# A change to a kernel

A Trainium2 kernel in raw Bass. Each change is traced through the code before it is run; then its result is given, and at the end why.

## The inputs

From the reference program:

~~~python
kernel_name = 'mk_adj_ffn_d2_adj_r2_713ed9'
~~~

The reference program's inputs, by name, type and shape:

~~~text
x: float32 [2048, 128]
adj: int32 [2048, 2048]
L0_gnn_W_gcn: float32 [127, 127]
L0_gnn_W_att: float32 [128, 128]
L0_gnn_a_att: float32 [256, 1]
L0_ffn_weight: float32 [128, 128]
L0_ffn_bias: float32 [128]
L1_gnn_W: float32 [128, 128]
L1_gnn_a: float32 [256, 1]
L1_ffn_Wq_pk: float32 [128, 1024]
L1_ffn_pk_keys: float32 [2, 128, 8, 64]
L1_ffn_Wq: float32 [128, 1024]
L1_ffn_keys_table: float32 [131072, 128]
L1_ffn_values_table: float32 [131072, 128]
L1_ffn_Wo: float32 [1024, 128]
~~~

## The kernel

This version passes the check below. Parts that the changes do not touch are left out, as marked.

~~~python
from contextlib import ExitStack
import concourse.bass as bass
from concourse import mybir
F32 = mybir.dt.float32
BF16 = mybir.dt.bfloat16
I32 = mybir.dt.int32
U32 = mybir.dt.uint32
ALU = mybir.AluOpType
ACT = mybir.ActivationFunctionType
X = mybir.AxisListType.X
P = 128
N = 2048
T = N // P
D = 128
G = 4
GT = T // G
GC = N // G
HEADS = 8
NKEY = 128
TOPK = 16
DK = D // 2
NKV = NKEY * NKEY
QSCALE = float(D) ** -0.5
LN_EPS = 1e-5
# ... lines 25 to 28 left out
MIN_NORM = 1e-15
LNS_EPS = 1e-8
ALPHA = 0.2
# ... lines 32 to 41 stand in the diff
    def __init__(self):
        self.n = 0
    def one(self):
        self.n += 1
        return 1
def build(nc, x_d, adj_d, wg_d, watt_d, aatt_d, wffn_d, bffn_d, wgat_d, agat_d, wpkq_d, pkk_d, table_d, wo_d, out_d):
    with ExitStack() as ctx:
        def sb(name, shape, dt=F32):
            return ctx.enter_context(nc.sbuf_tensor(name, shape, dt))
        def sem(name):
            return ctx.enter_context(nc.semaphore(name))
        ps = ctx.enter_context(nc.psum_tensor("ps", [P, 8, 512], F32))
        xs = sb("xs", [P, T, D])
        aT = sb("aT", [P, N])
        work = sb("work", [P, 5 * N])
        ring = sb("ring", [P, RING, TOPK, 2 * D])
# ... lines 58 to 64 left out
        hB = work[:, 3 * N:4 * N].rearrange("p (t d) -> p t d", t=T)
        s2b = work[:, 4 * N:5 * N]
        xnf, uf, hBf, xsf = work[:, 0:N], work[:, N:2 * N], work[:, 3 * N:4 * N], xs[:, :, :].rearrange("p t d -> p (t d)")
        maskb = ring[:, :, :, :].rearrange("p r k c -> p (r k c)").bitcast(BF16).rearrange("p (t n) -> p t n", t=T)
        ptg = work[:, 0:N].rearrange("p (s n) -> p s n", s=4)
# ... lines 70 to 76 left out
        ident = sb("ident", [P, P])
# ... lines 78 to 89 left out
        stats = sb("stats", [P, T, 6])
        mv = sb("mv", [P, T, 2])
# ... lines 92 to 98 left out
        rinv = sb("rinv", [P, T])
        wpkq = sb("wpkq", [P, 2 * D])
        keyd = sb("keyd", [P, 2 * NKEY])
        wo = sb("wo", [P, D])
        qpk = sb("qpk", [P, P])
        qT = sb("qT", [P, 8, P])
        sim = sb("sim", [P, 2, 2 * NKEY])
# ... lines 106 to 110 left out
        best = sb("best", [P, 2, TOPK])
# ... lines 112 to 115 left out
        rows = sb("rows", [P, RING, TOPK], U32)
        nbest = sb("nbest", [P, 2])
        wexp = sb("wexp", [P, 2, TOPK])
        wsum = sb("wsum", [P, 2])
        wrec = sb("wrec", [P, 2])
# ... lines 121 to 126 stand in the diff
        nmax = sb("nmax", [P, 2])
        psum_row = sb("psum_row", [P, 4])
        prec = sb("prec", [P, 4])
        oT = sb("oT", [P, P])
        in_x, in_w, in_wg, in_adj = sem("in_x"), sem("in_w"), sem("in_wg"), [sem(f"in_adj{i}") for i in range(3)]
        const_pool = sem("const_pool")
        wg_zero, const_ok, sign_ok = sem("wg_zero"), sem("const_ok"), sem("sign_ok")
        staged_free, dve_done, act_done = sem("staged_free"), sem("dve_done"), sem("act_done")
        to_act, from_act = sem("to_act"), sem("from_act")
        rows_ready, tr_full, tr_sb = sem("rows_ready"), sem("tr_full"), sem("tr_sb")
        mm_full, mm_read, prep_sb = sem("mm_full"), sem("mm_read"), sem("prep_sb")
        abs_ready, sgn_ready, sgn_full, sgn_sb = sem("abs_ready"), sem("sgn_ready"), sem("sgn_full"), sem("sgn_sb")
        t_ready, v_ready, lr_ready = sem("t_ready"), sem("v_ready"), sem("lr_ready")
        p_ready, p_used, pt_full, pt_sb = sem("p_ready"), sem("p_used"), sem("pt_full"), sem("pt_sb")
        hp_full, hp_free = sem("hp_full"), sem("hp_free")
# ... lines 142 to 147 stand in the diff
        gathered = [[sem(f"gathered{i}_{q}") for q in range(QUARTERS)] for i in range(RING)]
        slot_free = sem("slot_free")
        kv_full, kt_full, kt_sb = sem("kv_full"), sem("kt_full"), sem("kt_sb")
        s_full, nmax_full, prob_full = sem("s_full"), sem("nmax_full"), sem("prob_full")
        ot_full, ot_sb, proj_full, bank1_free = sem("ot_full"), sem("ot_sb"), sem("proj_full"), sem("bank1_free")
        out_ready, out_done = sem("out_ready"), sem("out_done")
        block = ctx.enter_context(nc.Block())
        @block.sync
        def _(sp):
            sp.dma_start(xs[:, :, :], x_d.rearrange("(t p) d -> p t d", p=P)).then_inc(in_x, 16)
# ... lines 158 to 161 left out
            def load_head(h):
                sp.dma_start(wpkq[:, :], wpkq_d[h]).then_inc(head_in, 16)
                sp.dma_start(keyd[0:DK, 0:NKEY], pkk_d[h, 0:DK, :]).then_inc(head_in, 16)
                sp.dma_start(keyd[DK:2 * DK, NKEY:2 * NKEY], pkk_d[h, DK:2 * DK, :]).then_inc(head_in, 16)
# ... lines 166 to 211 left out
        def _(dve):
# ... lines 213 to 217 left out
            def ask():
                dve.wait_ge(from_act, 1)
                dve.sem_inc(from_act, -1)
            def layernorm(to_turn=True):
                dve.wait_ge(dve_done, c.n)
                for t in range(T):
                    v.bn_stats(stats[:, t, :], xs[:, t, :]).then_inc(dve_done, c.one())
                dve.wait_ge(dve_done, c.n)
                for t in range(T):
                    v.bn_aggr(mv[:, t, :], stats[:, t, :]).then_inc(dve_done, c.one())
                dve.wait_ge(dve_done, c.n)
                v.tensor_scalar(S[0], mv[:, :, 1], LN_EPS, None, ALU.add).then_inc(to_act, 1)
                ask()
                v.reciprocal(S[2], S[1]).then_inc(dve_done, c.one())
                dve.wait_ge(dve_done, c.n)
                v.tensor_tensor(S[1], S[0], S[2], ALU.mult).then_inc(dve_done, c.one())
                dve.wait_ge(dve_done, c.n)
                v.tensor_tensor(S[1], S[1], S[2], ALU.mult).then_inc(dve_done, c.one())
                dve.wait_ge(dve_done, c.n)
                v.tensor_scalar(S[1], S[1], -0.5, 1.5, ALU.mult, ALU.add).then_inc(dve_done, c.one())
                dve.wait_ge(dve_done, c.n)
                v.tensor_tensor(S[2], S[2], S[1], ALU.mult).then_inc(dve_done, c.one())
                dve.wait_ge(dve_done, c.n)
                for t in range(T):
                    ins = v.tensor_scalar(xn[:, t, :], xs[:, t, :], mv[:, t, 0:1], S[2][:, t:t + 1],
                                         ALU.subtract, ALU.mult)
                    if to_turn and t % GT == GT - 1:
                        ins.then_inc(rows_ready, 1)
                    else:
                        ins.then_inc(dve_done, c.one())
                dve.wait_ge(dve_done, c.n)
# ... lines 249 to 328 left out
            def masked(layer, t):
                if layer == 0:
                    dve.wait_ge(in_adj[t % 3], 16 * (t // 3 + 1))
                    v.tensor_scalar(maskb[:, t, :], staged[:, t % 3, :], 0.0, MASK_FILL, ALU.is_le, ALU.mult).then_inc(dve_done, c.one())
                    dve.wait_ge(dve_done, c.n)
                    dve.sem_inc(staged_free, 1)
                slots = ROW_SLOTS[layer]
                if t >= slots:
                    dve.wait_ge(p_used, 1)
                    dve.sem_inc(p_used, -1)
                v.tensor_tensor_reduce(prow_of(layer, t), s2b[:, :], maskb[:, t, :], 1.0, LOWEST,
                                            ALU.add, ALU.max, mrow[:, t:t + 1]).then_inc(dve_done, c.one())
                if layer == 1 and t > 0:
                    leaky(t - 1)
                dve.wait_ge(dve_done, c.n)
                col = slice(t, t + 1)
                if layer == 0:
                    v.tensor_tensor(mq[:, col], mrow[:, col], s1[:, col], ALU.add).then_inc(dve_done, c.one())
                    dve.wait_ge(dve_done, c.n)
                    v.tensor_tensor(nb[:, col], s1[:, col], mq[:, col], ALU.subtract).then_inc(t_ready, 1)
                else:
                    dve.sem_inc(t_ready, 1)
                    v.tensor_tensor(mq[:, col], mrow[:, col], s1[:, col], ALU.add).then_inc(dve_done, c.one())
                    dve.wait_ge(dve_done, c.n)
# ... lines 353 to 384 stand in the diff
                    v.tensor_scalar(xnf[:, cols], uf[:, cols], 0.0, None, ALU.min).then_inc(to_act, 1)
                for g in range(G):
                    cols = slice(g * GC, (g + 1) * GC)
                    ask()
                    v.scalar_tensor_tensor(hBf[:, cols], xnf[:, cols], -1.0, uf[:, cols], ALU.add, ALU.max).then_inc(dve_done, c.one())
                dve.wait_ge(dve_done, c.n)
            dve.wait_ge(in_w, 16 * 7)
            dve.wait_ge(const_ok, 1)
            for layer in range(2):
                v.tensor_scalar(a2b[:, layer, :], ones[:, :], avec[:, layer, 1:2], None, ALU.mult).then_inc(dve_done, c.one())
            v.scalar_tensor_tensor(wabs[:, :], wffn[:, :], -1.0, wffn[:, :], ALU.mult, ALU.max).then_inc(dve_done, c.one())
            dve.wait_ge(dve_done, c.n)
            v.tensor_scalar(wabs[:, :], wabs[:, :], LNS_EPS, None, ALU.add).then_inc(dve_done, c.one())
# ... lines 398 to 404 stand in the diff
            ask()
            v.tensor_scalar(S[7], S[6], ARC_MIN, None, ALU.max).then_inc(dve_done, c.one())
            v.tensor_scalar(S[10], S[5], MIN_NORM, None, ALU.max).then_inc(dve_done, c.one())
            dve.wait_ge(dve_done, c.n)
            v.tensor_scalar(S[8], S[7], 1.0, None, ALU.subtract).then_inc(dve_done, c.one())
            v.reciprocal(S[11], S[10]).then_inc(dve_done, c.one())
            dve.wait_ge(dve_done, c.n)
            v.scalar_tensor_tensor(S[9], S[7], 1.0, S[8], ALU.add, ALU.mult).then_inc(to_act, 1)
            ask()
            v.tensor_tensor(S[13], S[7], S[12], ALU.add).then_inc(to_act, 1)
            ask()
            v.tensor_tensor(S[15], S[14], S[11], ALU.mult).then_inc(dve_done, c.one())
            dve.wait_ge(dve_done, c.n)
            v.tensor_tensor(xn[:, :, 1:D], hB[:, :, 1:D], bc(S[15], D - 1), ALU.mult).then_inc(to_act, 1)
            ask()
            v.tensor_scalar(hB[:, :, 1:D], xn[:, :, 1:D], 0.5, 0.5, ALU.mult, ALU.add).then_inc(dve_done, c.one())
            dve.wait_ge(dve_done, c.n)
            v.tensor_tensor(u[:, :, 1:D], hB[:, :, 1:D], hB[:, :, 1:D], ALU.mult).then_inc(dve_done, c.one())
            dve.wait_ge(dve_done, c.n)
            v.tensor_reduce(S[3], u[:, :, 1:D], X, ALU.add).then_inc(to_act, 1)
            ask()
            v.tensor_scalar(S[5], S[4], MIN_NORM, None, ALU.max).then_inc(to_act, 1)
            ask()
            v.reciprocal(S[8], S[5]).then_inc(dve_done, c.one())
            v.tensor_tensor(S[9], S[6], S[7], ALU.subtract).then_inc(dve_done, c.one())
# ... lines 430 to 433 left out
            v.tensor_tensor(u[:, :, 1:D], hB[:, :, 1:D], bc(S[10], D - 1), ALU.mult).then_inc(dve_done, c.one())
# ... lines 435 to 437 left out
            v.tensor_scalar(S[14], S[12], 1.0, None, ALU.add).then_inc(to_act, 1)
            v.tensor_tensor(xs[:, :, 1:D], xs[:, :, 1:D], u[:, :, 1:D], ALU.add).then_inc(dve_done, c.one())
            ask()
            v.tensor_tensor(xs[:, :, 0], xs[:, :, 0], S[15], ALU.add).then_inc(dve_done, c.one())
            layernorm()
            for g in range(G):
                dve.wait_ge(xT_sb, 1)
                dve.sem_inc(xT_sb, -1)
                cols = slice(g * GC, (g + 1) * GC)
                v.scalar_tensor_tensor(hT[:, cols], aT[:, cols], -1.0, aT[:, cols], ALU.mult, ALU.max).then_inc(dve_done, c.one())
                dve.wait_ge(dve_done, c.n)
                v.tensor_scalar(hT[:, cols], hT[:, cols], LNS_EPS, None, ALU.add).then_inc(abs_ready, 1)
            for g in range(G):
                dve.wait_ge(sgn_sb, 1)
                dve.sem_inc(sgn_sb, -1)
                cols = slice(g * GC, (g + 1) * GC)
                v.tensor_tensor(xnf[:, cols], ps[:, g, :], uf[:, cols], ALU.mult).then_inc(dve_done, c.one())
                dve.wait_ge(dve_done, c.n)
                v.tensor_tensor(xn[:, g * GT:(g + 1) * GT, :], xn[:, g * GT:(g + 1) * GT, :],
                                     bffn[:, :].unsqueeze(1).to_broadcast([P, GT, D]), ALU.add).then_inc(dve_done, c.one())
                dve.wait_ge(dve_done, c.n)
# ... lines 459 to 468 stand in the diff
                s = t % 2
                dve.wait_ge(sim_sb, 1)
                dve.sem_inc(sim_sb, -1)
                dve.sem_inc(sim_free, 1)
                v.max(half[:, 0, 0, 0:8], sim[:, s, 0:NKEY])
                v.max(half[:, 1, 0, 0:8], sim[:, s, NKEY:2 * NKEY]).then_inc(dve_done, c.one())
            def find_replace(t):
                s = t % 2
                for p in range(2):
                    one = sim[:, s, p * NKEY:(p + 1) * NKEY]
                    v.match_replace(simr[:, p, :], half[:, p, 0, 0:8], one, LOWEST)
                    v.max_index(pos[:, p, 0:8], half[:, p, 0, 0:8], one)
            def find_second(t):
                for p in range(2):
                    v.max(half[:, p, 0, 8:16], simr[:, p, :])
            def find_index(t):
                for p in range(2):
                    v.max_index(pos[:, p, 8:16], half[:, p, 0, 8:16], simr[:, p, :])
            def find_rows(t):
                v.tensor_copy(half[:, 0, 1, :], pos[:, 0, :])
                v.tensor_scalar(half[:, 1, 1, :], pos[:, 1, :], float(NKEY), hoff[:, 0:1], ALU.mult, ALU.add)
            def find_pairs(t):
# ... lines 491 to 497 left out
            def find_best(t):
                v.tensor_copy(cand_ps, cand[:, 1, :])
                v.max(best[:, t % 2, 0:8], cand[:, 0, :])
            def find_best_replace(t):
# ... lines 502 to 504 left out
            def find_best_second(t):
# ... lines 506 to 521 left out
            def weigh_1(t):
                dve.wait_ge(wexp_ready, 1)
                dve.sem_inc(wexp_ready, -1)
                v.reciprocal(wrec[:, t % 2:t % 2 + 1], wsum[:, t % 2:t % 2 + 1])
            def weigh_2(t):
                v.tensor_scalar(wgt[:, t % 4, :], wexp[:, t % 2, :], wrec[:, t % 2:t % 2 + 1], None, ALU.mult)
            def sum_rows(t, k):
                row, w = ring[:, t % RING, k, :], wgt[:, t % 4, k:k + 1]
# ... lines 530 to 532 left out
                return v.scalar_tensor_tensor(a, row, w, a, ALU.mult, ALU.add)
# ... lines 534 to 543 left out
            def add_out_2(t):
                if t == T - 1:
                    dve.sem_inc(wo_used, 1)
                v.scalar_tensor_tensor(xs[:, t, :], ps[:, 1, P:2 * P], prec[:, t % 4:t % 4 + 1], xs[:, t, :],
                                       ALU.mult, ALU.add).then_inc(bank1_free, 1)
            def add_sums(t):
                v.tensor_tensor(kv[:, t, :], acc[:, t % 2, :], acc_ps, ALU.add).then_inc(kv_full, 1)
            def landed(h, t, q):
                dve.wait_ge(gathered[t % RING][q], h * (16 * QK * (T // RING)) + 16 * QK * (t // RING + 1))
# ... lines 553 to 565 stand in the diff
                    f(t)
                    settle()
                look_up_5(t)
            def step(h, t, first, last):
                a = (t + AHEAD) % T
                find = not (last and t >= T - AHEAD)
                prev = not (first and t == 0)
                out = not (first and t < 2)
                weigh = not (last and t >= T - AHEAD + 1)
                if t == T - AHEAD and find:
                    v.tensor_scalar(hoff[:, :], hoff[:, :], float(NKV), None, ALU.add)
# ... lines 577 to 579 left out
                if find:
                    find_replace(a)
                if out:
                    add_out_1((t - 2) % T)
                if t == 1:
                    add_sums(0)
                    v.drain()
                if last and t == T - 1:
# ... lines 588 to 628 left out
                if find:
                    find_best_second(a)
                sum_pair(t, 14)
                settle()
                dve.sem_inc(slot_free, 1)
# ... lines 634 to 637 left out
                if t > 0:
                    add_sums(t)
                    if not find:
                        v.drain()
# ... lines 642 to 647 left out
                    look_up_4(a)
                    settle()
                    look_up_5(a)
# ... lines 651 to 665 stand in the diff
            for t in range(T):
                step(0, t, True, False)
            settle()
# ... lines 669 to 680 left out
            v.drain()
            add_out_2(T - 2)
            add_out_1(T - 1)
            v.drain()
            v.scalar_tensor_tensor(xs[:, T - 1, :], ps[:, 1, P:2 * P], prec[:, 3:4], xs[:, T - 1, :],
                                   ALU.mult, ALU.add).then_inc(out_ready, 1)
        @block.scalar
        def _(act):
# ... lines 689 to 699 left out
            def answer(out, in_, func, scale=1.0):
                act.wait_ge(to_act, 1)
                act.sem_inc(to_act, -1)
                s.activation(out, in_, func, scale=scale).then_inc(from_act, 1)
            def turned(reader):
                for g in range(G):
                    act.wait_ge(tr_full, 1)
                    act.sem_inc(tr_full, -1)
                    s.activation(aT[:, g * GC:(g + 1) * GC], ps[:, g, :], ACT.Copy).then_inc(reader, 1)
# ... lines 709 to 720 left out
            turned(tr_sb)
            act.wait_ge(in_w, 16 * 7)
            s.activation(wsgn[:, :], wffn[:, :], ACT.Sign).then_inc(sign_ok, 1)
            def prepare():
                for g in range(G):
                    act.wait_ge(hT_full, 1)
                    act.sem_inc(hT_full, -1)
                    s.activation(hT[:, g * GC:(g + 1) * GC], ps[:, g, :], ACT.Copy).then_inc(hT_sb, 1)
            def attend(layer):
                def turned_probs(n):
                    act.wait_ge(pt_full, 1)
                    act.sem_inc(pt_full, -1)
                    s.activation(ptg[:, n % 3, :], ps[:, TURN_BANKS[n % 3], :], ACT.Copy).then_inc(pt_sb, 1)
                def add_s1(t):
                    act.wait_ge(t_ready, 1)
                    act.sem_inc(t_ready, -1)
                    row = prow_of(1, t)
                    s.activation(row, row, ACT.Identity, bias=s1[:, t:t + 1]).then_inc(v_ready, 1)
                def probs(t):
                    row = prow_of(layer, t)
                    if layer == 0:
                        act.wait_ge(t_ready, 1)
                        act.sem_inc(t_ready, -1)
                    else:
                        act.wait_ge(lr_ready, 1)
# ... lines 746 to 751 stand in the diff
                probs(0)
                if layer == 1:
# ... lines 754 to 766 stand in the diff
                answer(xnf[:, g * GC:(g + 1) * GC], xnf[:, g * GC:(g + 1) * GC], ACT.Exp)
            answer(sc[:, 5:7, :], sc[:, 3:5, :], ACT.Sqrt)
            answer(S[12], S[9], ACT.Sqrt)
            answer(S[14], S[13], ACT.Ln)
            answer(xn[:, :, 1:D], xn[:, :, 1:D], ACT.Tanh, scale=0.5)
            answer(S[4], S[3], ACT.Sqrt)
            act.wait_ge(to_act, 1)
            act.sem_inc(to_act, -1)
            s.activation(S[6], S[5], ACT.Exp)
            s.activation(S[7], S[5], ACT.Exp, scale=-1.0).then_inc(from_act, 1)
            answer(S[15], S[14], ACT.Sqrt)
            answer(S[1], S[0], ACT.Sqrt)
            turned(xT_sb)
            for g in range(G):
                act.wait_ge(abs_ready, 1)
                act.sem_inc(abs_ready, -1)
                s.activation(sgT[:, g * GC:(g + 1) * GC], aT[:, g * GC:(g + 1) * GC], ACT.Sign).then_inc(sgn_ready, 1)
            for g in range(G):
                act.wait_ge(sgn_full, 1)
                act.sem_inc(sgn_full, -1)
                s.activation(uf[:, g * GC:(g + 1) * GC], ps[:, 4 + g, :], ACT.Sign).then_inc(sgn_sb, 1)
            answer(S[1], S[0], ACT.Sqrt)
# ... lines 789 to 798 stand in the diff
                s.activation(qpk[:, :], ps[:, 2, 0:P], ACT.Copy)
                s.activation(qT[:, t % 8, :], ps[:, 2, P:2 * P], ACT.Copy, scale=QSCALE).then_inc(qp_sb, 1)
                act.wait_ge(sim_full, 1)
                act.sem_inc(sim_full, -1)
# ... lines 803 to 813 stand in the diff
                L = (t + 1) * P
                s.activation(prob[:, t % 2, 0:L], ps[:, 4:8, :].rearrange("p b n -> p (b n)")[:, 0:L], ACT.Exp,
                             bias=nmax[:, t % 2:t % 2 + 1], accum_out=psum_row[:, t % 4:t % 4 + 1]).then_inc(prob_full, 1)
            def turned_out(t, parity):
                for b in range(t // 4 + 1):
# ... lines 819 to 821 left out
                    s.activation(pts[:, (parity + b) % 2, 0:n * P], ps[:, 2 + (parity + b) % 2, 0:n * P],
                                 ACT.Copy).then_inc(pt_sb, 1)
                act.wait_ge(ot_full, 1)
                act.sem_inc(ot_full, -1)
                s.activation(oT[:, :], ps[:, 1, 0:P], ACT.Copy).then_inc(ot_sb, 1)
            def key_out(t):
                act.wait_ge(kt_full, 1)
# ... lines 829 to 838 stand in the diff
                    softmax(t - 1)
                    key_out(t)
                    turned_out(t - 1, PARITY[t - 1])
                    return
                if not (first and t == 0):
                    softmax((t - 1) % T)
# ... lines 845 to 854 stand in the diff
                for t in range(T):
                    step(t, False, False)
            for t in range(T):
# ... lines 858 to 861 left out
        def _(pe):
            m = nc.tensor
            def turn(rows_sem):
                for g in range(G):
                    pe.wait_ge(rows_sem, 1)
                    pe.sem_inc(rows_sem, -1)
                    for i in range(GT):
                        ins = m.transpose(ps[:, g, i * P:(i + 1) * P], xn[:, g * GT + i, :], ident[:, :])
                    ins.then_inc(tr_full, 1)
            pe.wait_ge(const_ok, 1)
            turn(rows_ready)
            pe.wait_ge(in_wg, 16)
            for g in range(G):
                pe.wait_ge(tr_sb, 1)
                pe.sem_inc(tr_sb, -1)
                for i in range(GT):
                    t = g * GT + i
                    ins = m.matmul(ps[:, 4 + g, i * P:(i + 1) * P], aT[:, t * P:(t + 1) * P], wg[:, :],
                                   start=True, stop=True)
                ins.then_inc(mm_full, 1)
            turn(rows_ready)
            def prepare(w, layer):
                for g in range(G):
                    pe.wait_ge(tr_sb, 1)
                    pe.sem_inc(tr_sb, -1)
                    m.matmul(ps[:, g, :], w[:, :], aT[:, g * GC:(g + 1) * GC], start=True, stop=True).then_inc(hT_full, 1)
                for g in range(G):
                    for i in range(GT):
                        t = g * GT + i
                        ins = m.matmul(ps[:, 4 + g, i * P:(i + 1) * P], aT[:, t * P:(t + 1) * P], w[:, :],
                                       start=True, stop=True)
                    ins.then_inc(h_full, 1)
                pe.wait_ge(h_sb, 1)
                pe.sem_inc(h_sb, -1)
                pe.wait_ge(hT_sb, G)
                pe.sem_inc(hT_sb, -G)
                for t in range(T):
                    ins = m.matmul(ps[:, 4, t:t + 1], hT[:, t * P:(t + 1) * P], avec[:, layer, 0:1], start=True, stop=True)
                ins.then_inc(s_full1, 1)
                for g in range(G):
                    m.matmul(ps[:, g, :], a2b[:, layer, :], hT[:, g * GC:(g + 1) * GC], start=True, stop=True).then_inc(s2_full, 1)
                pe.wait_ge(h_sb, G - 1)
                pe.sem_inc(h_sb, -(G - 1))
                pe.wait_ge(s2_sb, 1)
# ... lines 906 to 911 stand in the diff
                        pe.wait_ge(p_ready, 1)
                        pe.sem_inc(p_ready, -1)
                    row = prow_of(layer, t)
                    for i in range(4):
                        j = 4 * b + i
                        ins = m.transpose(ps[:, TURN_BANKS[n % 3], i * P:(i + 1) * P], row[:, j * P:(j + 1) * P], ident[:, :])
# ... lines 918 to 931 stand in the diff
                    if b == T // 4 - 1:
                        ins.then_inc(hp_full, 1)
                turn_probs(0)
                turn_probs(1)
                for n in range(len(blocks)):
# ... lines 937 to 944 stand in the diff
            prepare(watt, 0)
            attend(0)
            turn(rows_ready)
            pe.wait_ge(sign_ok, 1)
            for g in range(G):
# ... lines 950 to 954 left out
                for i in range(GT):
                    t = g * GT + i
                    ins = m.matmul(ps[:, 4 + g, i * P:(i + 1) * P], sgT[:, t * P:(t + 1) * P], wsgn[:, :],
                                   start=True, stop=True)
                ins.then_inc(sgn_full, 1)
# ... lines 960 to 968 stand in the diff
                    pe.sem_inc(head_in, -48)
                pe.wait_ge(sim_free, 1)
                pe.sem_inc(sim_free, -1)
                cols = aT[:, t * P:(t + 1) * P]
                m.matmul(ps[:, 2, 0:P], wpkq[:, 0:D], cols, start=True, stop=True)
                m.matmul(ps[:, 2, P:2 * P], wpkq[:, D:2 * D], cols, start=True, stop=True).then_inc(qp_full, 1)
                pe.wait_ge(qp_sb, 1)
                pe.sem_inc(qp_sb, -1)
                m.matmul(ps[:, 3, 0:2 * P], qpk[:, :], keyd[:, :], start=True, stop=True).then_inc(sim_full, 1)
            def turn_keys(t):
                pe.wait_ge(kv_full, 1)
                pe.sem_inc(kv_full, -1)
                m.transpose(ps[:, 2, 0:P], kv[:, t, 0:D], ident[:, :]).then_inc(kt_full, 1)
            def scores(t):
                pe.wait_ge(kt_sb, 1)
                pe.sem_inc(kt_sb, -1)
                for at in range(0, t * P, 512):
                    w = min(512, t * P - at)
                    m.matmul(ps[:, 4 + at // 512, 0:w], qT[:, t % 8, :], kT[:, at:at + w], start=True, stop=True)
                own = ps[:, 4 + t // 4, t * P % 512:t * P % 512 + P]
                m.matmul(own, ident[:, :], causal[:, :], start=True, stop=False)
                m.matmul(own, qT[:, t % 8, :], kT[:, t * P:(t + 1) * P], start=False, stop=True).then_inc(s_full, 1)
# ... lines 991 to 993 left out
            def values(t, parity):
                last = t // 4
                def turn_probs(b):
                    for j in range(4 * b, min(4 * b + 4, t + 1)):
                        ins = m.transpose(ps[:, 2 + (parity + b) % 2, j % 4 * P:(j % 4 + 1) * P],
                                          prob[:, t % 2, j * P:(j + 1) * P], ident[:, :])
                    ins.then_inc(pt_full, 1)
# ... lines 1001 to 1003 left out
                for b in range(last + 1):
                    if b < last:
# ... lines 1006 to 1008 left out
                    for j in range(4 * b, min(4 * b + 4, t + 1)):
                        ins = m.matmul(ps[:, 1, 0:P], kv[:, j, D:2 * D], pts[:, (parity + b) % 2, j % 4 * P:(j % 4 + 1) * P],
                                       start=(j == 0), stop=(j == t))
                ins.then_inc(ot_full, 1)
                if t == 0:
                    pe.wait_ge(wo_in, 16)
                    pe.sem_inc(wo_in, -16)
                pe.wait_ge(ot_sb, 1)
# ... lines 1017 to 1024 stand in the diff
                if not (first and t == 0):
                    exponentials()
                if last and t == T - 1:
# ... lines 1028 to 1030 left out
                    return
                if not (first and t == 0):
                    values((t - 1) % T, PARITY[(t - 1) % T])
# ... lines 1034 to 1042 stand in the diff
                for t in range(T):
                    step(t, False, False)
            for t in range(T):
# ... lines 1046 to 1078 left out
~~~

## The check

Each version is built for the chip and then run in the instruction-level simulator with its race detector on. The run must end, and the outputs must be finite and agree with the reference within bounds. A version can fail by a data race, a semaphore race, a deadlock, NaN or inf, wrong values, a read of memory that it has not written, or a refusal by the build. The simulator fills memory that was never written with NaN and refuses most reads of bytes that still belong to an earlier tile.

## Change 1, to the kernel above

~~~diff
--- before.py
+++ after.py
@@ -32,10 +32,17 @@
 RING = 4
 QUARTERS = 4
 QK = TOPK // QUARTERS
-AHEAD = 2
+AHEAD = 4
 ROW_SLOTS = (3, 6)
-OUT_BANKS = (0, 1, 5, 6)
+OUT_BANKS = ((0, 1, 5, 6), (1, 5, 6))
 TURN_BANKS = (2, 3, 4)
+GROUPS = [(0, 1), (1, 4), (4, 8), (8, 12), (12, 16)]
+GROUP_AT = {13: 0, 23: 1, 43: 2, 58: 3}
+QUERY_AT = {15: 0, 25: 1, 37: 2, 50: 3}
+SIM_AT = {17: 0, 27: 1, 39: 2, 52: 3}
+ELU_AT = {7: 0, 17: 1, 34: 2, 50: 3}
+NORM_AT = {10: 0, 20: 1, 37: 2, 55: 3}
+BEST_AT = {32: 0, 46: 1, 60: 2}
 STAIRS = [(0, 1, 16), (1, 1, 8), (2, 2, 5), (4, 4, 3), (8, 8, 1)]
 NCAND = sum(n * w for _, n, w in STAIRS)
 class Count:
@@ -121,6 +128,7 @@
         wgt = sb("wgt", [P, 4, TOPK])
         hoff = sb("hoff", [P, 1])
         acc = sb("acc", [P, 2, 2 * D])
+        fin = sb("fin", [P, 4, D])
         acc_ps = ps[:, 0, 0:2 * D]
         iota_ps = ps[:, 0, 2 * D:2 * D + NCAND]
         cand_ps = ps[:, 0, 3 * D:3 * D + NCAND]
@@ -142,6 +150,7 @@
         h_full, hT_full, hT_sb, h_sb, s_full1, s2_full = sem("h_full"), sem("hT_full"), sem("hT_sb"), sem("h_sb"), sem("s_full1"), sem("s2_full")
         s2_sb, s1_sb = sem("s2_sb"), sem("s1_sb")
         xT_sb = sem("xT_sb")
+        bank7_free, act_ln = sem("bank7_free"), sem("act_ln")
         head_in, head_used, wo_in, wo_used = sem("head_in"), sem("head_used"), sem("wo_in"), sem("wo_used")
         qp_full, qp_sb, sim_full, sim_sb, sim_free = sem("qp_full"), sem("qp_sb"), sem("sim_full"), sem("sim_sb"), sem("sim_free")
         best_ready, wexp_ready, rows_full = sem("best_ready"), sem("wexp_ready"), sem("rows_full")
@@ -353,32 +362,70 @@
                     v.scalar_tensor_tensor(mm[:, col], mq[:, col], ALPHA, mq[:, col], ALU.mult, ALU.max).then_inc(dve_done, c.one())
                     dve.wait_ge(dve_done, c.n)
                     v.tensor_scalar(nb[:, col], mm[:, col], -1.0, None, ALU.mult).then_inc(dve_done, c.one())
+                    if t % RING == RING - 1:
+                        dve.sem_inc(slot_free, 1)
             def leaky(t):
                 dve.wait_ge(v_ready, 1)
                 dve.sem_inc(v_ready, -1)
                 row = prow_of(1, t)
                 v.scalar_tensor_tensor(row, row, ALPHA, row, ALU.mult, ALU.max).then_inc(lr_ready, 1)
-            def collect(t):
+            def collect(layer, t):
                 dve.wait_ge(hp_full, 1)
                 dve.sem_inc(hp_full, -1)
                 v.reciprocal(rinv[:, t:t + 1], rsum[:, t:t + 1]).then_inc(dve_done, c.one())
                 dve.wait_ge(dve_done, c.n)
-                v.tensor_scalar(u[:, t, :], ps[:, OUT_BANKS[t % 4], 0:D], rinv[:, t:t + 1], None, ALU.mult).then_inc(dve_done, c.one())
+                v.tensor_scalar(u[:, t, :], ps[:, OUT_BANKS[layer][t % len(OUT_BANKS[layer])], 0:D], rinv[:, t:t + 1], None, ALU.mult).then_inc(dve_done, c.one())
                 dve.wait_ge(dve_done, c.n)
                 dve.sem_inc(hp_free, 1)
-            def attend(layer):
-                slots = ROW_SLOTS[layer]
-                lag = slots if layer == 0 else slots - 1
+            def rows_done(layer):
+                dve.wait_ge(p_used, ROW_SLOTS[layer])
+                dve.sem_inc(p_used, -ROW_SLOTS[layer])
+            def attend_first():
+                lag = ROW_SLOTS[0]
                 for t in range(T):
-                    masked(layer, t)
+                    masked(0, t)
                     if t >= lag:
-                        collect(t - lag)
-                if layer == 1:
-                    leaky(T - 1)
+                        collect(0, t - lag)
                 for t in range(T - lag, T):
-                    collect(t)
-                dve.wait_ge(p_used, slots)
-                dve.sem_inc(p_used, -slots)
+                    collect(0, t)
+                rows_done(0)
+            def elu_in(g):
+                lo, hi = GROUPS[g]
+                v.tensor_scalar(fin[:, 0:hi - lo, :], u[:, lo:hi, :], 0.0, None, ALU.min).then_inc(to_act, 1)
+            def elu_out(g):
+                lo, hi = GROUPS[g]
+                part = fin[:, 0:hi - lo, :]
+                ask()
+                v.scalar_tensor_tensor(part, part, -1.0, u[:, lo:hi, :], ALU.add, ALU.max).then_inc(dve_done, c.one())
+                dve.wait_ge(dve_done, c.n)
+                v.tensor_tensor(xs[:, lo:hi, :], xs[:, lo:hi, :], part, ALU.add).then_inc(dve_done, c.one())
+                dve.wait_ge(dve_done, c.n)
+                for t in range(lo, hi):
+                    v.bn_stats(stats[:, t, :], xs[:, t, :]).then_inc(dve_done, c.one())
+                dve.wait_ge(dve_done, c.n)
+                for t in range(lo, hi):
+                    v.bn_aggr(mv[:, t, :], stats[:, t, :]).then_inc(dve_done, c.one())
+                dve.wait_ge(dve_done, c.n)
+                v.tensor_scalar(S[0][:, lo:hi], mv[:, lo:hi, 1], LN_EPS, None, ALU.add).then_inc(to_act, 1)
+            def normal(g):
+                lo, hi = GROUPS[g]
+                var, tmp, r = S[0][:, lo:hi], S[1][:, lo:hi], S[2][:, lo:hi]
+                ask()
+                v.tensor_tensor(tmp, var, r, ALU.mult).then_inc(dve_done, c.one())
+                dve.wait_ge(dve_done, c.n)
+                v.tensor_tensor(tmp, tmp, r, ALU.mult).then_inc(dve_done, c.one())
+                dve.wait_ge(dve_done, c.n)
+                v.tensor_scalar(tmp, tmp, -0.5, 1.5, ALU.mult, ALU.add).then_inc(dve_done, c.one())
+                dve.wait_ge(dve_done, c.n)
+                v.tensor_tensor(r, r, tmp, ALU.mult).then_inc(dve_done, c.one())
+                dve.wait_ge(dve_done, c.n)
+                for t in range(lo, hi):
+                    ins = v.tensor_scalar(fin[:, t - lo, :], xs[:, t, :], mv[:, t, 0:1], S[2][:, t:t + 1],
+                                          ALU.subtract, ALU.mult)
+                    if t == hi - 1:
+                        ins.then_inc(rows_ready, 1)
+                    else:
+                        ins.then_inc(dve_done, c.one())
             def elu():
                 for g in range(G):
                     cols = slice(g * GC, (g + 1) * GC)
@@ -398,7 +445,7 @@
             dve.wait_ge(dve_done, c.n)
             dve.sem_inc(prep_sb, 1)
             prepare(0)
-            attend(0)
+            attend_first()
             elu()
             square_sum(S[3], hB, xn)
             v.tensor_scalar(S[4], S[3], 1.0, None, ALU.add).then_inc(to_act, 1)
@@ -459,10 +506,6 @@
                 v.tensor_tensor(xsf[:, cols], xsf[:, cols], xnf[:, cols], ALU.add).then_inc(dve_done, c.one())
             layernorm()
             prepare(1)
-            attend(1)
-            elu()
-            v.tensor_tensor(xsf, xsf, hBf, ALU.add).then_inc(dve_done, c.one())
-            layernorm()
             def settle():
                 dve.wait_ge(dve_done, c.n)
             def find_start(t):
@@ -553,13 +596,16 @@
             def sum_pair(t, k):
                 sum_rows(t, k)
                 sum_rows(t, k + 1).then_inc(dve_done, c.one())
-            def find_all(t):
+            def find_halves(t):
                 find_start(t)
                 if t == 0:
                     v.tensor_copy(iota_ps, iota[:, :])
                 settle()
-                for f in (find_replace, find_second, find_index, find_rows, find_pairs, find_best, find_best_replace,
-                          find_best_second):
+                for f in (find_replace, find_second, find_index):
+                    f(t)
+                    v.drain()
+            def find_all(t):
+                for f in (find_rows, find_pairs, find_best, find_best_replace, find_best_second):
                     f(t)
                     v.drain()
                 for f in (find_best_index, look_up_1, look_up_2, look_up_3, look_up_4):
@@ -651,15 +697,68 @@
                 if last and t == T - 1:
                     settle()
                     dve.sem_inc(out_ready, 1)
-            dve.sem_inc(slot_free, RING)
+            def weigh(t):
+                weigh_1(t)
+                v.drain()
+                weigh_2(t)
             dve.sem_inc(sim_free, 1)
             dve.sem_inc(bank1_free, 1)
-            for t in range(AHEAD):
-                find_all(t)
-                if t < AHEAD - 1:
-                    weigh_1(t)
-                    v.drain()
-                    weigh_2(t)
+            for t in range(6):
+                masked(1, t)
+            collect(1, 0)
+            elu_in(0)
+            masked(1, 6)
+            elu_out(0)
+            collect(1, 1)
+            masked(1, 7)
+            normal(0)
+            collect(1, 2)
+            masked(1, 8)
+            collect(1, 3)
+            elu_in(1)
+            masked(1, 9)
+            elu_out(1)
+            find_halves(0)
+            normal(1)
+            find_all(0)
+            masked(1, 10)
+            collect(1, 4)
+            collect(1, 5)
+            masked(1, 11)
+            collect(1, 6)
+            find_halves(1)
+            find_all(1)
+            masked(1, 12)
+            collect(1, 7)
+            elu_in(2)
+            masked(1, 13)
+            elu_out(2)
+            collect(1, 8)
+            weigh(0)
+            masked(1, 14)
+            normal(2)
+            collect(1, 9)
+            find_halves(2)
+            find_all(2)
+            masked(1, 15)
+            leaky(T - 1)
+            collect(1, 10)
+            collect(1, 11)
+            elu_in(3)
+            collect(1, 12)
+            elu_out(3)
+            weigh(1)
+            find_halves(3)
+            normal(3)
+            find_all(3)
+            collect(1, 13)
+            collect(1, 14)
+            collect(1, 15)
+            rows_done(1)
+            elu_in(4)
+            weigh(2)
+            elu_out(4)
+            normal(4)
             settle()
             dve.sem_inc(dve_done, -c.n)
             c.n = 0
@@ -746,6 +845,21 @@
                         act.sem_inc(lr_ready, -1)
                     s.activation(row, row, ACT.Exp, bias=nb[:, t:t + 1],
                                  accum_out=rsum[:, t:t + 1]).then_inc(p_ready, 1)
+                def beside(n):
+                    if layer == 0:
+                        return
+                    if n in ELU_AT:
+                        elu_exp(ELU_AT[n])
+                    if n in NORM_AT:
+                        norm_root(NORM_AT[n])
+                    if n - 1 in GROUP_AT:
+                        group_out(GROUP_AT[n - 1])
+                    if n - 1 in QUERY_AT:
+                        query_out()
+                    if n - 1 in SIM_AT:
+                        sim_out(SIM_AT[n - 1])
+                    if n in BEST_AT:
+                        exp_best(BEST_AT[n])
                 if layer == 1:
                     add_s1(0)
                     add_s1(1)
@@ -754,13 +868,47 @@
                     add_s1(2)
                 for t in range(T):
                     turned_probs(4 * t)
+                    beside(4 * t)
                     if t + 1 < T:
                         probs(t + 1)
                     turned_probs(4 * t + 1)
+                    beside(4 * t + 1)
                     turned_probs(4 * t + 2)
+                    beside(4 * t + 2)
                     if layer == 1 and t + 3 < T:
                         add_s1(t + 3)
                     turned_probs(4 * t + 3)
+                    beside(4 * t + 3)
+            def elu_exp(g):
+                lo, hi = GROUPS[g]
+                answer(fin[:, 0:hi - lo, :], fin[:, 0:hi - lo, :], ACT.Exp)
+            def norm_root(g):
+                lo, hi = GROUPS[g]
+                act.wait_ge(to_act, 1)
+                act.sem_inc(to_act, -1)
+                s.activation(S[1][:, lo:hi], S[0][:, lo:hi], ACT.Ln).then_inc(act_ln, 1)
+                act.wait_ge(act_ln, 1)
+                act.sem_inc(act_ln, -1)
+                s.activation(S[2][:, lo:hi], S[1][:, lo:hi], ACT.Exp, scale=-0.5).then_inc(from_act, 1)
+            def group_out(g):
+                lo, hi = GROUPS[g]
+                act.wait_ge(tr_full, 1)
+                act.sem_inc(tr_full, -1)
+                s.activation(aT[:, lo * P:hi * P], ps[:, 7, 0:(hi - lo) * P], ACT.Copy).then_inc(bank7_free, 1)
+            def query_out():
+                act.wait_ge(qp_full, 1)
+                act.sem_inc(qp_full, -1)
+                s.activation(qpk[:, :], ps[:, 7, 0:P], ACT.Copy).then_inc(qp_sb, 1)
+            def sim_out(t):
+                act.wait_ge(sim_full, 1)
+                act.sem_inc(sim_full, -1)
+                s.activation(sim[:, t % 2, :], ps[:, 7, 2 * P:4 * P], ACT.Copy).then_inc(sim_sb, 1)
+                s.activation(qT[:, t % 8, :], ps[:, 7, P:2 * P], ACT.Copy, scale=QSCALE).then_inc(bank7_free, 1)
+            def exp_best(t):
+                act.wait_ge(best_ready, 1)
+                act.sem_inc(best_ready, -1)
+                s.activation(wexp[:, t % 2, :], best[:, t % 2, :], ACT.Exp, bias=nbest[:, t % 2:t % 2 + 1],
+                             accum_out=wsum[:, t % 2:t % 2 + 1]).then_inc(wexp_ready, 1)
             prepare()
             attend(0)
             for g in range(G):
@@ -789,10 +937,11 @@
             turned(tr_sb)
             prepare()
             attend(1)
-            for g in range(G):
-                answer(xnf[:, g * GC:(g + 1) * GC], xnf[:, g * GC:(g + 1) * GC], ACT.Exp)
-            answer(S[1], S[0], ACT.Sqrt)
-            turned(tr_sb)
+            elu_exp(4)
+            norm_root(4)
+            group_out(4)
+            query_out()
+            sim_out(AHEAD)
             def project_out(t):
                 act.wait_ge(qp_full, 1)
                 act.sem_inc(qp_full, -1)
@@ -803,11 +952,6 @@
                 if t == T - 1:
                     act.sem_inc(head_used, 1)
                 s.activation(sim[:, t % 2, :], ps[:, 3, 0:2 * P], ACT.Copy).then_inc(sim_sb, 1)
-            def exp_best(t):
-                act.wait_ge(best_ready, 1)
-                act.sem_inc(best_ready, -1)
-                s.activation(wexp[:, t % 2, :], best[:, t % 2, :], ACT.Exp, bias=nbest[:, t % 2:t % 2 + 1],
-                             accum_out=wsum[:, t % 2:t % 2 + 1]).then_inc(wexp_ready, 1)
             def softmax(t):
                 act.wait_ge(nmax_full, 1)
                 act.sem_inc(nmax_full, -1)
@@ -829,10 +973,10 @@
                 act.sem_inc(kt_full, -1)
                 s.activation(kT[:, t * P:(t + 1) * P], ps[:, 2, 0:P], ACT.Copy).then_inc(kt_sb, 1)
             def step(t, first, last):
-                if not (last and t >= T - 1):
-                    exp_best((t + 1) % T)
-                if not (last and t >= T - 3):
-                    project_out((t + 3) % T)
+                if not (last and t >= T - AHEAD + 1):
+                    exp_best((t + AHEAD - 1) % T)
+                if not (last and t >= T - AHEAD - 1):
+                    project_out((t + AHEAD + 1) % T)
                 if t == 1:
                     key_out(0)
                 if last and t == T - 1:
@@ -845,10 +989,6 @@
                     turned_out((t - 1) % T, PARITY[(t - 1) % T])
                 if t > 0:
                     key_out(t)
-            project_out(0)
-            project_out(1)
-            exp_best(0)
-            project_out(2)
             for t in range(T):
                 step(t, True, False)
             with act.Fori(1, HEADS - 1):
@@ -906,6 +1046,7 @@
                 pe.sem_inc(s2_sb, -1)
             def attend(layer):
                 blocks = [(t, b) for t in range(T) for b in range(T // 4)]
+                banks = len(OUT_BANKS[layer])
                 def turn_probs(n):
                     t, b = blocks[n]
                     if b == 0:
@@ -918,14 +1059,14 @@
                     ins.then_inc(pt_full, 1)
                 def sum_probs(n):
                     t, b = blocks[n]
-                    if b == 0 and t >= 4:
+                    if b == 0 and t >= banks:
                         pe.wait_ge(hp_free, 1)
                         pe.sem_inc(hp_free, -1)
                     pe.wait_ge(pt_sb, 1)
                     pe.sem_inc(pt_sb, -1)
                     for i in range(4):
                         j = 4 * b + i
-                        ins = m.matmul(ps[:, OUT_BANKS[t % 4], 0:D], ptg[:, n % 3, i * P:(i + 1) * P], hB[:, j, :],
+                        ins = m.matmul(ps[:, OUT_BANKS[layer][t % banks], 0:D], ptg[:, n % 3, i * P:(i + 1) * P], hB[:, j, :],
                                        start=(j == 0), stop=(j == T - 1))
                         if b == 1 and i == 0:
                             ins.then_inc(p_used, 1)
@@ -937,8 +1078,40 @@
                     if n + 2 < len(blocks):
                         turn_probs(n + 2)
                     sum_probs(n)
-                pe.wait_ge(hp_free, 4)
-                pe.sem_inc(hp_free, -4)
+                    if layer == 1:
+                        if n in GROUP_AT:
+                            group(GROUP_AT[n])
+                        if n in QUERY_AT:
+                            query(QUERY_AT[n])
+                        if n in SIM_AT:
+                            similar()
+                pe.wait_ge(hp_free, banks)
+                pe.sem_inc(hp_free, -banks)
+            def group(g):
+                lo, hi = GROUPS[g]
+                pe.wait_ge(rows_ready, 1)
+                pe.sem_inc(rows_ready, -1)
+                if g > 0:
+                    pe.wait_ge(bank7_free, 1)
+                    pe.sem_inc(bank7_free, -1)
+                for i in range(hi - lo):
+                    ins = m.transpose(ps[:, 7, i * P:(i + 1) * P], fin[:, i, :], ident[:, :])
+                ins.then_inc(tr_full, 1)
+            def query(t):
+                if t == 0:
+                    pe.wait_ge(head_in, 48)
+                    pe.sem_inc(head_in, -48)
+                pe.wait_ge(bank7_free, 1)
+                pe.sem_inc(bank7_free, -1)
+                pe.wait_ge(sim_free, 1)
+                pe.sem_inc(sim_free, -1)
+                cols = aT[:, t * P:(t + 1) * P]
+                m.matmul(ps[:, 7, 0:P], wpkq[:, 0:D], cols, start=True, stop=True)
+                m.matmul(ps[:, 7, P:2 * P], wpkq[:, D:2 * D], cols, start=True, stop=True).then_inc(qp_full, 1)
+            def similar():
+                pe.wait_ge(qp_sb, 1)
+                pe.sem_inc(qp_sb, -1)
+                m.matmul(ps[:, 7, 2 * P:4 * P], qpk[:, :], keyd[:, :], start=True, stop=True).then_inc(sim_full, 1)
             pe.wait_ge(in_w, 16 * 7)
             pe.wait_ge(prep_sb, 1)
             pe.sem_inc(prep_sb, -1)
@@ -960,9 +1133,11 @@
             turn(rows_ready)
             prepare(wgat, 1)
             attend(1)
-            turn(rows_ready)
-            pe.wait_ge(tr_sb, G)
-            pe.sem_inc(tr_sb, -G)
+            group(4)
+            query(AHEAD)
+            similar()
+            pe.wait_ge(bank7_free, 1)
+            pe.sem_inc(bank7_free, -1)
             def project(t):
                 if t == 0:
                     pe.wait_ge(head_in, 48)
@@ -1017,8 +1192,8 @@
                 pe.sem_inc(ot_sb, -1)
                 m.matmul(ps[:, 1, P:2 * P], oT[:, :], wo[:, :], start=True, stop=True).then_inc(proj_full, 1)
             def step(t, first, last):
-                if not (last and t >= T - 3):
-                    project((t + 3) % T)
+                if not (last and t >= T - AHEAD - 1):
+                    project((t + AHEAD + 1) % T)
                 if t == 1:
                     turn_keys(0)
                     scores(0)
@@ -1034,9 +1209,6 @@
                 if t > 0:
                     turn_keys(t)
                     scores(t)
-            project(0)
-            project(1)
-            project(2)
             for t in range(T):
                 step(t, True, False)
             with pe.Fori(1, HEADS - 1):
~~~

### Trace

Step 1, the hunks in order.
- Constants: `AHEAD` 2 to 4; `OUT_BANKS` per layer, layer 1 now (1, 5, 6); new tables `GROUPS`, `GROUP_AT`, `QUERY_AT`, `SIM_AT`, `ELU_AT`, `NORM_AT`, `BEST_AT`.
- Buffer `fin` [P, 4, D], 2 KiB per partition; semaphores `bank7_free`, `act_ln`.
- Vector: `masked` posts `slot_free` each fourth tile; `collect` takes a layer; `rows_done`, `attend_first`, `elu_in`, `elu_out`, `normal` are new; the layer-1 attention, elu and layernorm calls go; `find_all` is split by `find_halves`; a straight-line schedule replaces the old start.
- Scalar: `beside(n)` is called after every `turned_probs`; helpers `elu_exp`, `norm_root`, `group_out`, `query_out`, `sim_out` are new, and `exp_best` moves; the step offsets follow `AHEAD`.
- Tensor: `banks` replaces 4; `group`, `query`, `similar` work in bank 7; the tail and step offsets follow `AHEAD`.

Step 2, bank 7. The PE order by n is group 0 at 13, query 0 at 15, sim 0 at 17, group 1 at 23, query 1 at 25, sim 1 at 27, query 2 at 37, sim 2 at 39, group 2 at 43, query 3 at 50, sim 3 at 52, group 3 at 58, then group 4, query 4, sim 4. `bank7_free` is posted once by each `group_out` and once by each `sim_out`, 10 in all. The waits are groups 1 to 4, queries 0 to 4 and the closing one, also 10. Each wait matches the preceding reader. `similar` is held by `qp_sb`, which `query_out` posts after its read, so PE and Scalar do not overlap in that bank. No fault here.

Step 3, bank 0. Does a PE write meet the Vector use of `iota_ps` and `cand_ps` during layer 1? Layer-1 sums go to 1, 5, 6, transposes to 2, 3, 4, and the added work to 7. Bank 0 is left to Vector; the tuple `(1, 5, 6)` settles that.

Step 4, `fin` reuse. `elu_in(1)` overwrites `fin`, which `group(0)` transposes at n = 13. It follows `collect(1, 3)`, which waits for `hp_full` of t = 3, posted by the matmul at n = 15. The Trainium skill's tensor engine page says matmuls start and complete in program order, so the n = 13 transposes are over. The later pairs hold alike: 31 after 23, 47 after 43, 63 after 58.

Step 5, `slot_free` and the mask. `maskb` lies in `ring`; one ring slot of 16 x 256 fp32 is four mask rows. `dve.sem_inc(slot_free, 1)` comes after the waits on `dve_done` that follow the read of `maskb[:, t, :]`. Gather 0 needs mask rows 0 to 3, gather 3 rows 12 to 15; `find_all(3)` comes after `masked(1, 15)`. The Pool side is left out.

Step 6, Vector schedule at the start, against Scalar. Vector runs `masked(1, 0)` to `masked(1, 5)`, then `collect(1, 0)`, `elu_in(0)`, `masked(1, 6)`, `elu_out(0)`. In `masked`, `if layer == 1 and t > 0: leaky(t - 1)`, so `masked(1, 6)` contains `leaky(5)`, which begins with `dve.wait_ge(v_ready, 1)`. `leaky(0)` to `leaky(4)` have each consumed one `v_ready`, so `leaky(5)` needs the sixth, from `add_s1(5)`.

Step 7, where Scalar issues `add_s1(5)`. Before the loop come `add_s1(0)`, `add_s1(1)`, `probs(0)`, `add_s1(2)`. In the loop, `add_s1(t + 3)` stands after `turned_probs(4 * t + 2)` and `beside(4 * t + 2)`: `add_s1(3)` after n = 2, `add_s1(4)` after n = 6, `add_s1(5)` after n = 10. Between `turned_probs(10)` and `add_s1(5)` runs `beside(10)`.

Step 8, what `beside(10)` does. `NORM_AT = {10: 0, ...}`, so it calls `norm_root(0)`, which starts with `act.wait_ge(to_act, 1)`. Could a count be left over? `elu_in(0)` posts one, and `beside(7)`, by `ELU_AT = {7: 0, ...}`, takes it in `elu_exp(0)`. Earlier printed requests are paired with answers, and the printed Scalar `prepare` takes none; the Vector `prepare` is left out. The next printed post is the last line of `elu_out(0)`, `v.tensor_scalar(S[0][:, lo:hi], ...).then_inc(to_act, 1)`.

Step 9, the ring of waits. `elu_out(0)` follows `masked(1, 6)` in the Vector stream. `masked(1, 6)` stops in `leaky(5)` for `v_ready`. That comes from `add_s1(5)`, behind `norm_root(0)` in the Scalar stream. `norm_root(0)` waits for `elu_out(0)`. Each stream issues in program order, and the waits sit in the streams, so neither side moves.

Step 10, is that point really reached? Scalar needs `pt_full` for n up to 10. Tile 2's probabilities need `leaky(2)`, inside `masked(1, 3)`, and `turn_probs(12)` needs `probs(3)`, issued after n = 8 with `leaky(3)` inside `masked(1, 4)`. PE waits on `hp_free` only from t = 3, n = 12, and `collect(1, 0)` posts it. `collect(1, 0)` needs `hp_full` from n = 3. `masked(1, 6)` also waits for `p_used`, posted by PE at n = 1. So both engines arrive, and the stop does not depend on timing.

Step 11, is the order in step 6 perhaps softened by a post from elsewhere? `v_ready` is incremented in the printed code only by `add_s1`. `from_act` does not help, since Vector is short of `v_ready`. Group 1 shows the same shape: `elu_exp(1)` at n = 17 needs `elu_in(1)`, which follows `masked(1, 8)` with `leaky(7)`, fed by `add_s1(7)` after n = 18. That would be a second knot if the first were absent.

Step 12, the remaining places. `exp_best((t + AHEAD - 1) % T)` and `project((t + AHEAD + 1) % T)` keep the old spacing, with tokens 0 to 4 projected beforehand. `qT` has 8 slots, and token t + 5 falls on slot (t - 3) % 8, past its use. `wgt` slot (t + 3) % 4 is that of t - 1, already summed. `best` and `wexp` are two deep, and `weigh(0)` precedes `find_all(2)`, `weigh(1)` precedes `find_all(3)`. `fin` is written by `elu_in` before Scalar or PE reads it. The new activations read and write SBUF or PSUM in fp32, which Scalar may do.

Step 13, weighing. The bank, `fin` and slot orders hold in the printed lines. The fault met first is the cycle Vector `leaky(5)`, Scalar `add_s1(5)`, Scalar `norm_root(0)`, Vector `elu_out(0)`, certain on every schedule, with a like one at group 1. No output of the second half is produced before it. The forecast is a run that stops in layer 1 with Vector waiting on `v_ready` and Scalar on `to_act`.

Verdict before the run: it deadlocks (chance of passing: 4 in 100).

### Result

The version deadlocked.

~~~text
DeadlockException: Deadlock detected!
simulate(): machine quiescent with 5 timeline(s) still parked — deadlock:
  Core 0: DVE waits for ACT, ACT waits for DVE.
  The program has branches, so an instruction said to be still to come may never run.
  Core 0: DVE is stuck at I-1793 (EventSemaphore, just before kernel.py:371): v_ready (Sem126) is 0 and must be >= 1. ACT I-6582 (Activation, kernel.py:837) would add 1, but comes 7 instructions after I-6575, where ACT is stuck; 10 more instructions would add to it.
  Core 0: ACT is stuck at I-6575 (EventSemaphore, just before kernel.py:889): to_act (Sem113) is 0 and must be >= 1. DVE I-1812 (TensorScalarPtr, kernel.py:409) would add 1, but comes 11 instructions after I-1793, where DVE is stuck; 8 more instructions would add to it.
  Core 0: PL is stuck at I-142 (EventSemaphore, just before kernel.py:213): rows_full (Sem156) is 0 and must be >= 1. DVE I-1961 (TensorCopy, kernel.py:564) would add 1, but comes 117 instructions after I-1793, where DVE is stuck; 47 more instructions would add to it.
  Core 0: SP is stuck at I-93 (EventSemaphore, just before kernel.py:172): head_used (Sem146) is 0 and must be >= 1. ACT I-7141 (EventSemaphore, just before kernel.py:954) would add 1, but comes 393 instructions after I-6575, where ACT is stuck; 2 more instructions would add to it.
  Core 0: PE is stuck at I-9250 (EventSemaphore, just before kernel.py:1069): pt_sb (Sem131) is 0 and must be >= 1. ACT I-6585 (Activation, kernel.py:832) would add 1, but comes 9 instructions after I-6575, where ACT is stuck; 172 more instructions would add to it.
~~~

## Trying a fix

Step 9 found it: v_ready 0 at kernel.py:371 is leaky(5); to_act 0 at 889 is norm_root(0), whose add at 409 closes elu_out(0). The same slip sits at GROUP_AT 13, ELU_AT 17, 34, 50 and NORM_AT 20, 37. Later table entries release the needed add_s1 first.

~~~diff
--- before.py
+++ after.py
@@ -38,9 +38,9 @@
 TURN_BANKS = (2, 3, 4)
 GROUPS = [(0, 1), (1, 4), (4, 8), (8, 12), (12, 16)]
-GROUP_AT = {13: 0, 23: 1, 43: 2, 58: 3}
+GROUP_AT = {14: 0, 23: 1, 43: 2, 58: 3}
 QUERY_AT = {15: 0, 25: 1, 37: 2, 50: 3}
 SIM_AT = {17: 0, 27: 1, 39: 2, 52: 3}
-ELU_AT = {7: 0, 17: 1, 34: 2, 50: 3}
-NORM_AT = {10: 0, 20: 1, 37: 2, 55: 3}
+ELU_AT = {7: 0, 19: 1, 35: 2, 51: 3}
+NORM_AT = {11: 0, 23: 1, 39: 2, 55: 3}
 BEST_AT = {32: 0, 46: 1, 60: 2}
 STAIRS = [(0, 1, 16), (1, 1, 8), (2, 2, 5), (4, 4, 3), (8, 8, 1)]
~~~

masked(1, k) needs add_s1(k - 1), issued after n = 4k - 14; every answer that Vector posts behind it now stands later. Group 0 at 14 still precedes query 0 at 15 and the matmul at 15 that frees fin. Post and wait counts stay equal, and no space is added. The left-out Pool and lookup lines, or a buffer overlap that the deadlock hid, remain the main risk, though the printed orders favour a pass. Chance of passing: 75 in 100.

The patched version passed the check.

The run confirms that the seven moved entries together clear the deadlock in the simulator, and nothing that it had hidden shows; the patched version was not run on a chip, and no entry was tested alone. The patch cures the fault: Scalar's waits in `elu_exp`, `norm_root` and `group_out` follow the `add_s1` calls that Vector needs first. It keeps the whole change and gives up one to three blocks of earliness at those entries. The printed code shows no other place to mend.

## Why change 1 failed

The rule comes from the code: each stream meets its waits in program order, so a post that the partner needs before it can answer must stand ahead of the wait for that answer. `add_s1(t + 3)` stood in the original too, but no `to_act` wait lay inside Scalar's layer-1 loop there.

A chip (not run) would hang too: the waits are real, and the Trainium skill's "Debugging Trainium Hangs" lists unsatisfiable semaphore waits as a cause.

The trace in hindsight. The forecast before the first run was right, by the real cause; steps 6 to 9 decided it.

The result settles step 8's doubt: `to_act` is 0, so the left-out Vector `prepare` leaves no spare count. It also bears out step 10: both engines reach the stop.

By the printed order, step 11's second knot was real in the failing version. The trace missed a knot through the Tensor engine: with `GROUP_AT` 13, `beside(14)` runs `group_out(0)`, which waits for `tr_full` ahead of `add_s1(6)`; PE's `group(0)` waits for `normal(0)`, which follows `masked(1, 7)` with `leaky(6)`, and that needs `add_s1(6)`. So "No fault here" in step 2 holds for the sharing of bank 7, but not for the place of group 0. With 14, `group_out(0)` runs in `beside(15)`, behind `add_s1(6)`. In the patched version `elu_exp(1)` stands at n = 19, behind `add_s1(7)` after n = 18. Step 5 left the Pool side open because its lines are left out; the patched version shows no fault there in the simulator.

To carry over. When new request-and-answer waits are placed inside an existing loop on one engine and the partner's schedule is written out by hand, list for each wait the last post the partner needs first, directly or through a third engine, and check that the loop issues that post before the wait.
